# A change to a kernel

A Trainium2 kernel in raw Bass. Each change is traced through the code before it is run; then its result is given, and at the end why.

## The inputs

The reference program's inputs, by name, type and shape:

~~~text
x: float32 [4, 256, 128]
ctx_1024: float32 [4, 512, 128]
mask_BxS2_bk0: bool [4, 512]
mask_BxS2_bf1: bool [4, 512]
mask_1x1xSxS2_if1: int32 [1, 1, 256, 512]
L0_attn_W_qkv: float32 [128, 384]
L0_attn_b_qkv: float32 [384]
L0_attn_W_proj: float32 [128, 128]
L0_attn_b_proj: float32 [128]
L0_xattn_q_w: float32 [128, 128]
L0_xattn_q_b: float32 [128]
L0_xattn_kv_w: float32 [128, 256]
L0_xattn_kv_b: float32 [256]
L0_xattn_proj_w: float32 [128, 128]
L0_xattn_proj_b: float32 [128]
L0_ffn_gate_w: float32 [128, 32]
L0_ffn_shared_gate_w: float32 [128, 256]
L0_ffn_shared_up_w: float32 [128, 256]
L0_ffn_shared_down_w: float32 [256, 128]
L0_ffn_routed_gate_w: float32 [32, 128, 256]
L0_ffn_routed_up_w: float32 [32, 128, 256]
L0_ffn_routed_down_w: float32 [32, 256, 128]
L1_attn_Wqkv: float32 [384, 128]
L1_attn_Wout: float32 [128, 128]
L1_xattn_Wq: float32 [128, 128]
L1_xattn_bq: float32 [128]
L1_xattn_Wk: float32 [128, 128]
L1_xattn_bk: float32 [128]
L1_xattn_Wv: float32 [128, 128]
L1_xattn_bv: float32 [128]
L1_xattn_Wo: float32 [128, 128]
L1_xattn_bo: float32 [128]
L1_ffn_gate_w: float32 [8, 128]
L1_ffn_w1: float32 [8, 512, 128]
L1_ffn_w2: float32 [8, 128, 512]
L1_ffn_w3: float32 [8, 512, 128]
L2_attn_Wq: float32 [128, 128]
L2_attn_bq: float32 [128]
L2_attn_Wk: float32 [128, 128]
L2_attn_bk: float32 [128]
L2_attn_Wv: float32 [128, 128]
L2_attn_bv: float32 [128]
L2_attn_Wo: float32 [128, 128]
L2_attn_bo: float32 [128]
L2_xattn_gm: float32 [128]
L2_xattn_bm: float32 [128]
L2_xattn_gl: float32 [128]
L2_xattn_bl: float32 [128]
L2_xattn_Wq: float32 [128, 1024]
L2_xattn_Wk: float32 [128, 1024]
L2_xattn_Wv: float32 [128, 1024]
L2_xattn_Wo: float32 [1024, 128]
L2_ffn_gate_w: float32 [8, 128]
L2_ffn_w1: float32 [8, 128, 512]
L2_ffn_b1: float32 [8, 512]
L2_ffn_w2: float32 [8, 512, 128]
L2_ffn_b2: float32 [8, 128]
L3_attn_mask: bool [1, 1, 256, 256]
L3_attn_Wq_down: float32 [32, 128]
L3_attn_Wkv_down: float32 [32, 128]
L3_attn_Wq_up: float32 [128, 32]
L3_attn_Wk_up: float32 [128, 32]
L3_attn_Wv_up: float32 [128, 32]
L3_attn_Wout: float32 [128, 128]
L3_xattn_Wq: float32 [128, 128]
L3_xattn_bq: float32 [128]
L3_xattn_Wk: float32 [128, 128]
L3_xattn_bk: float32 [128]
L3_xattn_Wv: float32 [128, 128]
L3_xattn_bv: float32 [128]
L3_xattn_Wo: float32 [128, 128]
L3_xattn_bo: float32 [128]
L3_ffn_w1: float32 [512, 128]
L3_ffn_w2: float32 [128, 512]
~~~

## The kernel

This version passes the check below. Parts that the changes do not touch are left out, as marked.

~~~python
from contextlib import ExitStack
import numpy as np
import concourse.bass as bass
from concourse import mybir
P = 128
B, S, D = 4, 256, 128
T = B * S
NT = T // P
S2 = 512
TC = B * S2
H, HD = 16, 8
NQ = H // 4
G = B * NQ
SCALE = float(HD) ** -0.5
BIG = float(2.0 ** 100)
EPS = 1e-5
TWO_ONES = np.array([0x3F803F80], np.uint32).view(np.float32)[0]
F32 = mybir.dt.float32
BF16 = mybir.dt.bfloat16
ALU = mybir.AluOpType
ACT = mybir.ActivationFunctionType
AX = mybir.AxisListType
TERMS = 6
Q_PART = [0, 0, 0, 1, 1, 2]
K_PART = [0, 1, 2, 0, 1, 0]
STACK = HD * TERMS
HALF = 64
PAIRS = H // 2
ROWS_A = STACK + 1
ROWS_B = STACK + 4
N_SUB = 12
ATTN = [
    dict(name="L0_attn", sub=0, cross=False, maximum=True, mask=None),
    dict(name="L0_xattn", sub=1, cross=True, maximum=True, mask="row"),
    dict(name="L1_attn", sub=3, cross=False, maximum=False, mask="causal"),
    dict(name="L3_attn", sub=9, cross=False, maximum=True, mask="full"),
    dict(name="L3_xattn", sub=10, cross=True, maximum=True, mask="full"),
]
W_OF = {}
W_COLS = 0
# ... lines 41 to 46 left out
C_OF = {n: i for i, n in enumerate([
    "L0_attn_q", "L0_attn_k", "L0_xattn_q", "L0_xattn_k", "L3_xattn_q", "L3_xattn_k",
    "L1_xattn_q", "L1_xattn_k", "zero"])}
R_OF = {n: i for i, n in enumerate([
# ... lines 51 to 53 left out
class Count:
    def __init__(self, sem, totals, step=1):
        self.sem, self.totals, self.step = sem, list(totals), step
    def at(self, use, n):
        return self.step * (sum(self.totals[:use]) + n)
def program(nc, a, ctx):
    sb = lambda name, shape, dt=F32: ctx.enter_context(nc.sbuf_tensor(name, shape, dt))
    new = lambda name: ctx.enter_context(nc.semaphore(name))
    counter = lambda name, totals, step=1: Count(new(name), totals, step)
    x = sb("x", [P, NT, D])
    h = sb("h", [P, NT, D])
    hT = sb("hT", [P, T])
    ctxT = sb("ctxT", [P, TC])
    w = sb("w", [P, W_COLS * D])
    bcol = sb("bcol", [P, len(C_OF)])
    brow = sb("brow", [P, len(R_OF), D])
    ident = sb("ident", [P, P])
    identb = sb("identb", [P, P], BF16)
    qs = sb("qs", [P, G * 4 * S], BF16)
    ks = sb("ks", [P, G * 4 * S], BF16)
    probs = sb("probs", [P, 2, 4, 2 * S2])
    v = sb("v", [P, TC // P, D])
    vaug = sb("vaug", [P, 2, 4, 4, 32])
# ... lines 77 to 93 left out
    ps = ctx.enter_context(nc.psum_tensor("ps", [P, 8, 512], F32))
    scr_q = nc.dram_tensor("scr_q", [B, TERMS, D, S], BF16, kind="Internal").ap()
    scr_k = {keys: nc.dram_tensor(f"scr_k{keys}", [B, 3, D, keys], BF16, kind="Internal").ap() for keys in (S, S2)}
    mrow_raw = sb("mrow_raw", [B, S2], mybir.dt.uint8)
    mrow = sb("mrow", [B, S2], BF16)
    m3a_raw = sb("m3a_raw", [P, 2, 2, S], mybir.dt.uint8)
    m3a = sb("m3a", [P, 2, 2 * S], BF16)
    wring2 = sb("wring2", [P, 2, 1536])
    m3x_raw = wring2[:, :, :].rearrange("p s n -> p (s n)")[:, 0:4 * S2].bitcast(mybir.dt.int32)
    m3x = sb("m3x", [P, 2, 2 * S2], BF16)
    def wt(name, n=1):
        c = W_OF[name] * D
        return w[:, c:c + n * D]
    def bank(i, lo=0, hi=512):
        return ps[:, i, lo:hi]
    A = range(len(ATTN))
    kt_n = [4 if c["cross"] else 2 for c in ATTN]
    units = [(8 if c["cross"] else 4) if c["maximum"] else 2 for c in ATTN]
    a_units = [4 if c["cross"] else 2 for c in ATTN]
    chunks = [6 if c["cross"] else 4 for c in ATTN]
    vgroups = [4 if c["cross"] else 2 for c in ATTN]
    maxed = [int(c["maximum"]) for c in ATTN]
    first_in = new("first_in")
# ... lines 117 to 142 left out
    a_mm = counter("a_mm", [G * u * m for u, m in zip(a_units, maxed)])
    a_max = counter("a_max", [G * u * m for u, m in zip(a_units, maxed)])
    m_split = counter("m_split", [G * m for m in maxed])
    m_tp = counter("m_tp", [G * m for m in maxed])
# ... lines 147 to 161 left out
    def link(eng, sem, ins):
        ins.then_inc(sem, 1)
        chained[sem.name] = chained.get(sem.name, 0) + 1
        eng.wait_ge(sem, chained[sem.name])
    def made(n):
        return {6: 8, 7: 6, 8: 7}.get(n, n)
    def norm_vector(dve, n, src=x, dst=h, affine=None):
        for j in range(NT):
# ... lines 170 to 185 left out
    def norm_gpsimd(pool, n):
        pool.wait_ge(ln_var.sem, ln_var.at(made(n), 1))
        pool.tensor_tensor(rstd[:, :], veps[:, :], mhalf[:, :], ALU.pow).then_inc(ln_rstd.sem, 1)
        pool.wait_ge(ln_rstd.sem, ln_rstd.at(made(n), 1))
    def norm_tensor(pe, n, src=h, after=None):
        pe.wait_ge(ln_h.sem, ln_h.at(made(n), 1))
        if after:
            pe.wait_ge(*after)
        for j in range(NT):
            ins = pe.transpose(bank(6 + j // 4, j % 4 * P, j % 4 * P + P), src[:, j, :], ident[:, :])
            if j % 4 == 3:
                ins.then_inc(ln_tp.sem, 1)
    def norm_scalar(act, n):
        for c in range(2):
            act.wait_ge(ln_tp.sem, ln_tp.at(n, c + 1))
            act.copy(hT[:, c * 512:c * 512 + 512], bank(6 + c)).then_inc(ln_hT.sem, 1)
    def bias_gpsimd(pool, sub, n, name):
        pool.wait_ge(ln_h.sem, ln_h.at(made(n), 1))
        pool.tensor_tensor(x[:, :, :], x[:, :, :],
                           brow[:, R_OF[name], :].unsqueeze(1).to_broadcast([P, NT, D]),
                           ALU.add).then_inc(x_biased.sem, 1)
        pool.wait_ge(x_biased.sem, x_biased.at(biased.index(sub), 1))
    class Attention:
        def __init__(self, n, norm):
            c = ATTN[n]
            self.n, self.norm, self.name, self.sub = n, norm, c["name"], c["sub"]
            self.cross, self.maximum, self.mask = c["cross"], c["maximum"], c["mask"]
            self.kt, self.u, self.nch, self.nv = kt_n[n], units[n], chunks[n], vgroups[n]
            self.ua = a_units[n]
            self.turns = self.outs = self.turned_outs = self.ys = 0
            self.keys = self.kt * P
            self.low_rank = self.name == "L3_attn"
            self.kin = ctxT if self.cross else hT
            self.lag = (2 if self.cross else 3) if self.maximum else 0
            self.bias = f"{self.name}_q" in C_OF
            self.chunk_order = [0, 2, 3, 1, 4, 5] if self.cross else [0, 2, 1, 3]
        def qv(self, g, c, r, rows, lo=0, hi=S):
            at = (g // NQ * PAIRS + g % NQ * 2 + c) * S
            return qs[HALF * r:HALF * r + rows, at + lo:at + hi]
        def kv(self, g, c, r, rows, lo=0, hi=None):
            at = (g // NQ * PAIRS + g % NQ * 2 + c) * self.keys
            return ks[HALF * r:HALF * r + rows, at + lo:at + (hi or self.keys)]
        def chunk(self, i):
            return (True, i) if i < 2 else (False, i - 2)
        def project_tensor(self, pe):
            n = self.n
            if self.low_rank:
                for c in range(2):
                    pe.wait_ge(ln_hT.sem, ln_hT.at(self.norm, c + 1))
                    pe.matmul(bank(c)[0:64, :], wt("L3_down")[:, 0:64], hT[:, c * 512:c * 512 + 512],
                              start=True, stop=True).then_inc(lat_mm.sem, 1)
                for c in range(2):
                    pe.wait_ge(lat_sb.sem, lat_sb.at(0, c + 1))
            for i in self.chunk_order:
                query, c = self.chunk(i)
                if query or not self.cross:
                    pe.wait_ge(ln_hT.sem, ln_hT.at(self.norm, c + 1))
                cols = slice(c * 512, c * 512 + 512)
# ... lines 244 to 246 left out
                else:
                    lhs = wt(f"{self.name}_{'q' if query else 'k'}")
                    rhs = (hT if query else self.kin)[:, cols]
                pe.matmul(bank(i), lhs, rhs, start=True, stop=True).then_inc(proj_mm.sem, 1)
            for c in range(self.nv):
# ... lines 252 to 299 left out
        def parts(self, i):
            query, c = self.chunk(i)
            return [(qpart if query else kpart)[:, k, c * 512:c * 512 + 512] for k in range(3)]
        def project_scalar(self, act):
            n = self.n
            for at in range(self.nch + 1):
                if at < self.nch:
                    i = self.chunk_order[at]
                    act.wait_ge(proj_f.sem, proj_f.at(n, at + 1))
                    act.copy(self.parts(i)[0], tmp[:, i * 512:i * 512 + 512]).then_inc(proj_p1.sem, 1)
                if at >= 1:
                    i = self.chunk_order[at - 1]
                    act.wait_ge(proj_r.sem, proj_r.at(n, at))
                    act.copy(self.parts(i)[1], tmp[:, i * 512:i * 512 + 512]).then_inc(proj_p2.sem, 1)
        def stack_sync(self, sp):
            n = self.n
            if self.mask == "row":
                sp.wait_ge(x_done.sem, x_done.at(self.sub - 1, 1))
                for b in range(B):
                    for r in range(2):
                        row, at = HALF * r + STACK, b * PAIRS * S2
                        sp.dma_start(ks[row:row + 1, at:at + PAIRS * S2].rearrange("p (h k) -> p h k", h=PAIRS),
                                     mrow[b:b + 1, :].unsqueeze(1).to_broadcast([1, PAIRS, S2])).then_inc(mask_in.sem, 16)
            loads = {1: [0], 2: [1], 4: [2], 5: [3]} if self.cross else {1: [0, 1], 3: [2, 3]}
            for at in range(self.nch + 1):
                if at < self.nch:
                    i = self.chunk_order[at]
                    query, c = self.chunk(i)
                    for k, part in enumerate(self.parts(i)):
                        ready = (proj_p1, proj_p2, proj_p3)[k]
                        sp.wait_ge(ready.sem, ready.at(n, at + 1))
                        if query:
                            terms = [t for t in range(TERMS) if Q_PART[t] == k]
                            for b in range(2):
                                sp.dma_start(scr_q[2 * c + b, terms[0]:terms[-1] + 1].rearrange("t r n -> r t n"),
                                             part[:, b * S:(b + 1) * S].unsqueeze(1).to_broadcast([P, len(terms), S])
                                             ).then_inc(spilled[i].sem, 16)
                        elif self.cross:
                            sp.dma_start(scr_k[S2][c, k], part).then_inc(spilled[i].sem, 16)
                        else:
                            sp.dma_start(scr_k[S][2 * c:2 * c + 2, k].rearrange("b r n -> r b n"),
                                         part.rearrange("p (b n) -> p b n", b=2)).then_inc(spilled[i].sem, 16)
                for b in loads.get(at - 1, ()):
                    self.load_sync(sp, b)
        def load_sync(self, sp, b):
            n = self.n
            for query in (True, False):
                cols = S if query else self.keys
                i = b * cols // 512 + (0 if query else 2)
                sp.wait_ge(spilled[i].sem, spilled[i].at(n, 1))
                scr = scr_q[b] if query else scr_k[cols][b]
                at = slice(b * PAIRS * cols, (b + 1) * PAIRS * cols)
                for r in range(2):
                    for first, terms in (((0, TERMS),) if query else ((0, 3), (3, 2), (5, 1))):
                        row = HALF * r + first * HD
                        sp.dma_start((qs if query else ks)[row:row + terms * HD, at],
                                     scr[0:terms].rearrange("k (d r h) n -> r (k d) (h n)", d=HD, r=2)[r]
                                     ).then_inc(stacked[b].sem, 16)
        def maxima_sync(self, sp):
            if not self.maximum:
                return
            for g in range(G):
                sp.wait_ge(m_sb.sem, m_sb.at(self.n, g + 1))
                at = (g // NQ * PAIRS + g % NQ * 2) * S
                for r in range(2):
                    row = HALF * r + ROWS_A
                    sp.dma_start(qs[row:row + 3, at:at + 2 * S], mT[6 * r:6 * r + 6, g % 2, :]).then_inc(m_in[g % 4].sem, 16)
        def a_tensor(self, pe, s, a):
            n, k = self.n, s * self.ua + a
            if a == 0 and s % NQ == 0:
                pe.wait_ge(stacked[s // NQ].sem, stacked[s // NQ].at(n, 1))
            if k == 0 and n in (0, 3):
                pe.wait_ge(rows_in.sem, rows_in.at(n // 3, 4))
            if k == 0 and self.mask == "row":
                pe.wait_ge(mask_in.sem, mask_in.at(0, 2 * B))
            if k >= 2:
                pe.wait_ge(a_max.sem, a_max.at(n, k - 1))
            full = self.mask == "full"
            at = k % 2 * 2
            c, tiles = (a // 2, (a % 2,)) if self.cross else (a, (0, 1))
            if full:
                mask = m3x[:, 0, tiles[0] * S2:(tiles[0] + 1) * S2] if self.cross else m3a[:, 0, :]
                for r in range(2):
                    pe.matmul(bank(at + r), identb[:, :], mask, start=True, stop=False, skip_group_check=True)
            for i, t in enumerate(tiles):
                for r in range(2):
                    ins = pe.matmul(bank(at + r, i * self.keys, (i + 1) * self.keys),
                                    self.qv(s, c, r, ROWS_A, t * P, (t + 1) * P), self.kv(s, c, r, ROWS_A),
                                    start=not full, stop=True, skip_group_check=True)
            ins.then_inc(a_mm.sem, 1)
        def a_vector(self, dve, s, a):
            n, k = self.n, s * self.ua + a
            if a == 0 and s >= 2:
                dve.wait_ge(m_split.sem, m_split.at(n, s - 1))
            dve.wait_ge(a_mm.sem, a_mm.at(n, k + 1))
            src = ps[:, k % 2 * 2:k % 2 * 2 + 2, :]
            if self.cross:
                out = mx[:, s % 2, :].rearrange("p (c r t) -> p c t r", c=2, r=2)[:, a // 2, a % 2, :]
            else:
                out = mx[:, s % 2, 4 * a:4 * a + 4]
                src = src.rearrange("p r (t k) -> p (r t) k", t=2)
            dve.tensor_reduce(out, src, AX.X, ALU.max, negate=True).then_inc(a_max.sem, 1)
        def split_gpsimd(self, pool, s):
            n = self.n
            m, r = (t[:, s % 2, :].rearrange("p (c r t) -> p t r c", c=2, r=2) for t in (mx, mres))
            part = lambda k: mpart[:, s % 2, :, :, k, :]
            do = lambda ins: link(pool, pchain, ins)
            if s >= 2:
                pool.wait_ge(m_tp.sem, m_tp.at(n, s - 1))
            pool.wait_ge(a_max.sem, a_max.at(n, (s + 1) * self.ua))
            do(pool.tensor_copy(part(0), m))
            do(pool.tensor_tensor(r, m, part(0), ALU.subtract))
            do(pool.tensor_copy(part(1), r))
            pool.tensor_tensor(part(2), r, part(1), ALU.subtract).then_inc(m_split.sem, 1)
            pool.wait_ge(m_split.sem, m_split.at(n, s + 1))
        def turn_tensor(self, pe, s):
            n = self.n
            pe.wait_ge(m_split.sem, m_split.at(n, s + 1))
            if self.outs:
                pe.wait_ge(o_div.sem, o_div.at(n, self.outs))
            if self.turned_outs:
                pe.wait_ge(oT_sb.sem, oT_sb.at(n, self.turned_outs))
            if self.cross and self.ys:
                pe.wait_ge(y_out.sem, y_out.at(n, self.ys))
            if self.turns:
                pe.wait_ge(m_sb.sem, m_sb.at(n, self.turns))
            self.turns += 1
            for qt in range(2):
                ins = pe.transpose(bank(7).bitcast(BF16)[0:12, qt * P:(qt + 1) * P],
                                   mpart[:, s % 2, qt, :, :, :].rearrange("p r k c -> p (r k c)"), identb[:, :])
            ins.then_inc(m_tp.sem, 1)
        def turn_scalar(self, act, s):
            n = self.n
            act.wait_ge(m_tp.sem, m_tp.at(n, s + 1))
            if s >= 2:
                act.wait_ge(m_in[s % 4 - 2].sem, m_in[s % 4 - 2].at(n, (s - 2) // 4 + 1))
            act.copy(mT[0:12, s % 2, :], bank(7).bitcast(BF16)[0:12, 0:S]).then_inc(m_sb.sem, 1)
        def unit(self, u):
            return (u // 4, u % 2, u // 2 % 2 * 2) if self.cross else (u // 2, u % 2, 0)
        def b_tensor(self, pe, s, u):
            n, k = self.n, s * self.u + u
            if not self.maximum:
                self.causal_tensor(pe, s, u)
                return
            c, r, kt0 = self.unit(u)
            if u == 0:
                pe.wait_ge(m_in[s % 4].sem, m_in[s % 4].at(n, s // 4 + 1))
            if k >= 2:
                pe.wait_ge(p_exp.sem, p_exp.at(n, k - 1))
            full = self.mask == "full"
            if full:
                mask = m3x[:, 1, kt0 * S:(kt0 + 2) * S] if self.cross else m3a[:, 1, :]
                pe.matmul(bank(4 + k % 2), identb[:, :], mask, start=True, stop=False, skip_group_check=True)
            for t in range(2):
                ins = pe.matmul(bank(4 + k % 2, t * S, (t + 1) * S),
                                self.kv(s, c, r, ROWS_B, (kt0 + t) * P, (kt0 + t + 1) * P), self.qv(s, c, r, ROWS_B),
                                start=not full, stop=True, skip_group_check=True)
            ins.then_inc(b_mm.sem, 1)
        def causal_tensor(self, pe, s, u):
            n, k = self.n, s * self.u + u
            if u == 0 and s % NQ == 0:
                pe.wait_ge(stacked[s // NQ].sem, stacked[s // NQ].at(n, 1))
            if k >= 2:
                pe.wait_ge(clipped.sem, clipped.at(n, k - 1))
            for t in range(2):
                for r in range(2):
                    ins = pe.matmul(bank(k % 2 * 2 + r, t * S, S + t * P),
                                    self.kv(s, u, r, STACK, t * P, (t + 1) * P), self.qv(s, u, r, STACK, t * P),
                                    start=True, stop=True)
            ins.then_inc(b_mm.sem, 1)
        def clip_vector(self, dve, s, u):
            n, k = self.n, s * self.u + u
            dve.wait_ge(b_mm.sem, b_mm.at(n, k + 1))
            if k >= 4:
                dve.wait_ge(p_exp.sem, p_exp.at(n, k - 3))
            dve.scalar_tensor_tensor(out=clip_sb[:, k % 4, :, :], in0=ps[:, k % 2 * 2:k % 2 * 2 + 2, 0:3 * P], scalar=-10.0,
                                     in1=cap[:, :].unsqueeze(1).to_broadcast([P, 2, 3 * P]),
                                     op0=ALU.max, op1=ALU.min).then_inc(clipped.sem, 1)
        def b_scalar(self, act, s, u):
            n, k = self.n, s * self.u + u
# ... lines 480 to 493 left out
        def values_gpsimd(self, pool, s):
            n, b, quad = self.n, s // NQ, s % NQ
            if s == 0:
                pool.wait_ge(v_sb.sem, v_sb.at(n, self.nv))
            if s >= 2:
                pool.wait_ge(av_mm.sem, av_mm.at(n, s - 1))
            src = v[:, b * self.kt:(b + 1) * self.kt, quad * 4 * HD:(quad + 1) * 4 * HD]
            pool.tensor_copy(vaug[:, s % 2, 0:self.kt, :, 0:HD],
                             src.rearrange("p t (j d) -> p t j d", j=4)).then_inc(va_set.sem, 1)
            pool.wait_ge(va_set.sem, va_set.at(n, s + 1))
        def av_tensor(self, pe, s, kt):
            n = self.n
            if kt == 0:
# ... lines 507 to 509 left out
                pe.wait_ge(p_exp.sem, p_exp.at(n, (s + 1) * self.u))
            q0 = P if self.mask == "causal" and kt else 0
            for j in range(4):
                ins = pe.matmul(ps[32 * j:32 * j + 32, 6, q0:S], vaug[:, s % 2, kt, j, :],
                                probs[:, s % 2, j, kt * S:(kt + 1) * S - q0],
                                start=(kt == 0), stop=(kt == self.kt - 1), skip_group_check=True)
            if kt == self.kt - 1:
                ins.then_inc(av_mm.sem, 1)
        def o_scalar(self, act, s):
            n = self.n
            act.wait_ge(av_mm.sem, av_mm.at(n, s + 1))
            if s >= 2:
                act.wait_ge(o_tp.sem, o_tp.at(n, s - 1))
            act.copy(osb[:, s % 2, :], bank(6, 0, S)).then_inc(o_sb.sem, 1)
        def o_tensor(self, pe, s):
# ... lines 525 to 528 left out
            if s:
                pe.wait_ge(o_div.sem, o_div.at(n, s))
            if not self.maximum and self.turned_outs:
                pe.wait_ge(oT_sb.sem, oT_sb.at(n, self.turned_outs))
            if self.ys:
# ... lines 534 to 538 left out
        def div_vector(self, dve, s):
            n, quad = self.n, s % NQ
            dve.wait_ge(o_tp.sem, o_tp.at(n, s + 1))
            if quad == 0 and s:
                dve.wait_ge(oT_tp.sem, oT_tp.at(n, s // NQ))
            src = bank(7, 0, S).rearrange("p (t j c) -> p t j c", t=2, j=4)
            link(dve, dchain, dve.reciprocal(rsum[:, :].rearrange("p (t j) -> p t j", t=2), src[:, :, :, HD]))
            for t in range(2):
                ins = dve.tensor_tensor(o[:, t, quad * 4 * HD:(quad + 1) * 4 * HD].rearrange("p (j d) -> p j d", j=4),
                                        src[:, t, :, 0:HD], rsum[:, 4 * t:4 * t + 4].unsqueeze(2).to_broadcast([P, 4, HD]),
                                        ALU.mult)
            ins.then_inc(o_div.sem, 1)
        def oT_tensor(self, pe, b):
            n = self.n
            pe.wait_ge(o_div.sem, o_div.at(n, NQ * (b + 1)))
            self.turned_outs += 1
            for t in range(2):
                ins = pe.transpose(bank(7, S + t * P, S + t * P + P), o[:, t, :], ident[:, :])
            ins.then_inc(oT_tp.sem, 1)
        def oT_scalar(self, act, b):
            n = self.n
            act.wait_ge(oT_tp.sem, oT_tp.at(n, b + 1))
            if b:
                act.wait_ge(y_mm.sem, y_mm.at(n, b))
            act.copy(oT[:, :], bank(7, S, 2 * S)).then_inc(oT_sb.sem, 1)
        def y_tensor(self, pe, b):
            n = self.n
            pe.wait_ge(oT_sb.sem, oT_sb.at(n, b + 1))
            if self.turns:
                pe.wait_ge(m_sb.sem, m_sb.at(n, self.turns))
            pe.wait_ge(o_div.sem, o_div.at(n, self.outs))
            self.ys += 1
            for t in range(2):
                ins = pe.matmul(bank(7, S + t * P, S + (t + 1) * P), oT[:, t * P:(t + 1) * P], wt(f"{self.name}_o"),
                                start=True, stop=True)
            ins.then_inc(y_mm.sem, 1)
        def y_vector(self, dve, b):
            n = self.n
            dve.wait_ge(y_mm.sem, y_mm.at(n, b + 1))
            if b == 0 and self.bias:
                dve.wait_ge(x_biased.sem, x_biased.at(biased.index(self.sub), 1))
            xb = x[:, 2 * b:2 * b + 2, :]
            dve.tensor_tensor(xb, xb, bank(7, S, 2 * S).rearrange("p (t d) -> p t d", d=D),
                              ALU.add).then_inc(y_out.sem, 1)
        def order(self):
            y_at, turn_at, o_at, oT_at = (1, 3, 5, 7) if self.cross else (0, 3, 1, 2)
            for s in range(G + self.lag + 4):
                e, o, d = s - self.lag, s - self.lag - 1, s - self.lag - 2
                last = lambda g: 0 <= g < G and g % NQ == NQ - 1
                if not self.maximum:
                    for u in range(2):
                        if 0 <= e < G:
# ... lines 591 to 637 left out
        def vector(self, dve):
            for what, s, u in self.order():
                if what == "a":
                    self.a_vector(dve, s, u)
                elif what == "b" and not self.maximum:
                    self.clip_vector(dve, s, u)
                elif what == "o_tp":
                    self.div_vector(dve, s)
                elif what == "y":
                    self.y_vector(dve, s)
        def scalar(self, act):
            for what, s, u in self.order():
                if what == "b":
                    self.b_scalar(act, s, u)
                elif what == "o":
                    self.o_scalar(act, s)
                elif what == "oT":
                    self.oT_scalar(act, s)
                elif what == "turn":
                    self.turn_scalar(act, s)
        def gpsimd(self, pool):
            for what, s, u in self.order():
                if what == "b" and u == 0:
                    self.values_gpsimd(pool, s)
                if what == "split":
                    self.split_gpsimd(pool, s)
    MOES = [dict(name="L0_ffn", sub=2, experts=32, chunks=2, shared=1, choices=1, gate_at=0),
# ... lines 665 to 667 left out
    GB = 4
    groups = [-(-n // GB) for n in blocks]
    SLOTS = max(blocks) * P
    WS = 5
    ROUND = 1.5 * 2.0 ** 23
    wring = sb("wring", [P, 2, 1536])
    gatew = sb("gatew", [P, 48])
    down = sb("expert_order", [P, 33])
# ... lines 676 to 685 left out
    expert_of = sb("expert_of", [P, 1], mybir.dt.int32)
    wslot = [wring[:, 0, :], wring[:, 1, :], wring2[:, 0, :], wring2[:, 1, :], tmp[:, 0:1536]]
    xin = tmp[:, 1536:2560].rearrange("p (s k d) -> p s k d", s=2, k=GB)
    xbT = tmp[:, 2560:3584].rearrange("p (s k n) -> p s k n", s=2, k=GB)
# ... lines 690 to 697 left out
    scr_x = nc.dram_tensor("scr_x", [SLOTS, D], F32, kind="Internal").ap()
    scr_y = nc.dram_tensor("scr_y", [SLOTS, D], F32, kind="Internal").ap()
# ... lines 700 to 721 left out
    def constant_rows(sp):
        for r in range(2):
            row = HALF * r + STACK
            sp.dma_start(ks[row:row + 4, :].bitcast(F32), a["rows"]).then_inc(rows_in.sem, 16)
            sp.dma_start(qs[row:row + 1, 0:B * PAIRS * S].bitcast(F32),
                         a["rows"][1:2, 0:B * PAIRS * S // 2]).then_inc(rows_in.sem, 16)
    class Mixture:
        def __init__(self, m, norm):
            c = MOES[m]
            self.m, self.norm, self.name, self.sub = m, norm, c["name"], c["sub"]
            self.e, self.c, self.shared, self.gate_at = c["experts"], c["chunks"], c["shared"], c["gate_at"]
            self.choices, self.nb, self.ng, self.sh = c["choices"], blocks[m], groups[m], sh[m]
            self.relu = self.name == "L2_ffn"
            self.width = self.c * P
            self.packed = a[f"{self.name}_w"]
        def weights(self, r):
            w, n = wslot[r % WS], self.width
            if self.relu:
                return w[:, 0:n], None, w[:, n:2 * n], w[:, 2 * n:2 * n + self.c]
            return w[:, 0:n], w[:, n:2 * n], w[:, 2 * n:3 * n], None
        def group(self, g):
            n = min(GB, self.nb - g * GB)
            return n, slice(g * GB * P, (g * GB + n) * P)
        def x_sync(self, sp, g):
            m = self.m
            n, rows = self.group(g)
            if g >= 2:
                sp.wait_ge(x_tp.sem, x_tp.at(m, g - 1))
            sp.dma_start(xin[:, g % 2, 0:n, :], scr_x[rows, :].rearrange("(k p) d -> p k d", p=P)
                         ).then_inc(x_in[g % 2].sem, 16)
# ... lines 752 to 771 left out
        def tensor(self, pe):
            m, e = self.m, self.e
            pe.wait_ge(ln_hT.sem, ln_hT.at(self.norm, 2))
            for t in range(NT):
                ins = pe.matmul(bank(7, t * 32, t * 32 + e), hT[:, t * P:(t + 1) * P],
                                gatew[:, self.gate_at:self.gate_at + e], start=True, stop=True)
            ins.then_inc(routed_mm.sem, 1)
# ... lines 779 to 812 left out
        def shared_up_tensor(self, pe, k):
            m = self.m
            gate, up, _, _ = self.weights(0)
            c, cols = k // 2, hT[:, k % 2 * 512:k % 2 * 512 + 512]
            if k >= 2:
                pe.wait_ge(hid_sb.sem, hid_sb.at(m, k - 1))
            pe.matmul(bank(k % 2), gate[:, c * P:(c + 1) * P], cols, start=True, stop=True)
            pe.matmul(bank(2 + k % 2), up[:, c * P:(c + 1) * P], cols, start=True, stop=True).then_inc(up_mm.sem, 1)
        def shared_down_tensor(self, pe):
            m = self.m
            last = self.weights(0)[2]
            pe.wait_ge(hid_sb.sem, hid_sb.at(m, self.sh))
            for half in range(2):
                for q in range(4):
                    t = half * 4 + q
                    for c in range(self.c):
                        ins = pe.matmul(bank(4 + half, q * P, q * P + P), shid[:, c, t * P:(t + 1) * P],
                                        last[:, c * D:(c + 1) * D], start=(c == 0), stop=(c == self.c - 1))
                ins.then_inc(down_mm.sem, 1)
        def turn_tensor(self, pe, g):
            m = self.m
            pe.wait_ge(x_in[g % 2].sem, x_in[g % 2].at(m, g // 2 + 1))
            if g == 0:
                pe.wait_ge(placed.sem, placed.at(m, 1))
            else:
                pe.wait_ge(x_T.sem, x_T.at(m, g))
            for k in range(self.group(g)[0]):
                ins = pe.transpose(bank(6 + g % 2, k * P, k * P + P), xin[:, g % 2, k, :], ident[:, :])
            ins.then_inc(x_tp.sem, 1)
        def up_tensor(self, pe, b):
# ... lines 843 to 850 left out
            for c in range(self.c):
                at = slice(c * P, (c + 1) * P)
                ins = pe.matmul(bank(k % 2)[:, at], gate[:, at], cols, start=True, stop=True)
                if up is not None:
                    ins = pe.matmul(bank(2 + k % 2)[:, at], up[:, at], cols, start=True, stop=True)
            ins.then_inc(up_mm.sem, 1)
        def down_tensor(self, pe, b):
            m, last = self.m, self.weights(b + self.shared)[2]
            pe.wait_ge(hid_sb.sem, hid_sb.at(m, self.sh + b + 1))
            if b >= 2:
                pe.wait_ge(y_sb.sem, y_sb.at(m, b - 1))
            elif self.shared:
                pe.wait_ge(mixed.sem, mixed.at(m, 1))
            for c in range(self.c):
                ins = pe.matmul(bank(4 + b % 2, 0, P), hid[:, b % 2, c * P:(c + 1) * P], last[:, c * D:(c + 1) * D],
                                start=(c == 0), stop=(c == self.c - 1))
            ins.then_inc(down_mm.sem, 1)
        def turn_scalar(self, act, g):
            m = self.m
            n = self.group(g)[0]
            act.wait_ge(x_tp.sem, x_tp.at(m, g + 1))
            if g >= 2:
                act.wait_ge(up_mm.sem, up_mm.at(m, self.sh + (g - 1) * GB))
            act.copy(xbT[:, g % 2, 0:n, :].rearrange("p k n -> p (k n)"),
                     bank(6 + g % 2, 0, n * P)).then_inc(x_T.sem, 1)
# ... lines 876 to 912 left out
        def choose_vector(self, dve):
# ... lines 914 to 919 left out
            def first_of(out, src, top, scratch, topcol):
                do(dve.tensor_tensor(out, src, wide(top), ALU.is_equal))
                do(dve.tensor_tensor(scratch, out, order, ALU.mult))
                do(dve.tensor_reduce(topcol, scratch, AX.X, ALU.max))
                do(dve.tensor_tensor(out, scratch, wide(topcol), ALU.is_equal))
            dve.wait_ge(routed_mm.sem, routed_mm.at(m, 1))
            do(dve.tensor_copy(L, bank(7, 0, NT * 32).rearrange("p (t e) -> p t e", e=32)[:, :, 0:e]))
            do(dve.tensor_reduce(col(0), L, AX.X, ALU.max))
            first_of(C, L, col(0), R2, col(4))
            if self.choices == 1:
                dve.tensor_copy(chosen_b[:, :, 0:e], C).then_inc(chosen.sem, 1)
                return
            do(dve.scalar_tensor_tensor(out=R1, in0=C, scalar=-BIG, in1=L, op0=ALU.mult, op1=ALU.add))
            do(dve.tensor_reduce(col(1), R1, AX.X, ALU.max))
            first_of(R2, R1, col(1), R1, col(4))
            do(dve.tensor_tensor(col(2), col(1), col(0), ALU.subtract))
# ... lines 936 to 938 left out
        def place_vector(self, dve):
# ... lines 940 to 943 left out
            L = lg[:, :, 0:e]
# ... lines 945 to 984 left out
        def shared_vector(self, dve, k):
            m = self.m
            dve.wait_ge(act_sb.sem, act_sb.at(m, k + 1))
            dve.tensor_tensor(shid[:, k // 2, k % 2 * 512:k % 2 * 512 + 512], gated[:, k % 2, :], bank(2 + k % 2),
                              ALU.mult).then_inc(hid_sb.sem, 1)
        def vector(self, dve):
# ... lines 991 to 1004 left out
            for b in range(self.nb + 1):
                k = self.sh + b
                if b < self.nb and not self.relu:
                    if b >= 2:
                        dve.wait_ge(down_mm.sem, down_mm.at(m, self.sh // 2 + b - 1))
# ... lines 1010 to 1062 left out
    NK = S2 // H
# ... lines 1064 to 1079 left out
    class Gathered:
# ... lines 1081 to 1086 left out
        pT = tmp[:, 2 * TC + 512 + 2 * T:2 * TC + 512 + 3 * T].rearrange("p (c n) -> p c n", c=NQ)
        oT = hT
        def sync(self, sp):
            sp.wait_ge(x_done.sem, x_done.at(self.sub - 1, 1))
            sp.dma_start(self.ctxg, a["ctxT_by_head"]).then_inc(g_ctx.sem, 16)
        def order(self):
            for t in range(NT + 2):
                if t < NT:
                    yield "score", t
                if 0 <= t - 1 < NT:
                    yield "turn", t - 1
                    if (t - 1) % 2:
                        yield "sum", (t - 1) // 2
        def tensor(self, pe):
            pe.wait_ge(g_ctx.sem, 16)
            for b in range(B):
                pe.matmul(bank(b), wt("L1_xattn_k"), self.ctxg[:, b * S2:(b + 1) * S2],
                          start=True, stop=True).then_inc(g_k_mm.sem, 1)
            for t in range(B * NQ):
# ... lines 1106 to 1109 left out
            for c in range(2):
                pe.wait_ge(ln_hT.sem, ln_hT.at(self.norm, c + 1))
                pe.matmul(bank(5 + c), wt("L1_xattn_q"), hT[:, c * 512:c * 512 + 512],
                          start=True, stop=True).then_inc(g_q_mm.sem, 1)
            pe.wait_ge(g_k_sb.sem, g_k_sb.at(0, B))
            pe.wait_ge(g_q_sb.sem, g_q_sb.at(0, 2))
            pe.wait_ge(g_v_sb.sem, g_v_sb.at(0, 1))
            for what, t in self.order():
                if what == "score":
                    if t >= 2:
                        pe.wait_ge(g_s_sub.sem, g_s_sub.at(0, t - 1))
                    pe.matmul(bank(t % 2), self.qT[:, t * P:(t + 1) * P], self.kbd[:, t // 2 * S2:(t // 2 + 1) * S2],
                              start=True, stop=True).then_inc(g_s_mm.sem, 1)
                elif what == "turn":
# ... lines 1124 to 1160 left out
        def vector(self, dve):
            do = lambda ins: link(dve, dchain, ins)
            for b in range(B):
                dve.wait_ge(g_k_mm.sem, g_k_mm.at(0, b + 1))
                dve.scalar_tensor_tensor(
                    out=self.kbd[:, b * S2:(b + 1) * S2].rearrange("p (h k) -> p h k", h=H),
                    in0=bank(b).rearrange("p (h k) -> p h k", h=H), scalar=bcol[:, C_OF["L1_xattn_k"]:C_OF["L1_xattn_k"] + 1],
                    in1=bmask[:, :].unsqueeze(2).to_broadcast([P, H, NK]), op0=ALU.add, op1=ALU.mult).then_inc(g_k_sb.sem, 1)
# ... lines 1169 to 1179 left out
            for what, t in self.order():
# ... lines 1181 to 1183 left out
                if what == "score":
                    src = bank(t % 2).rearrange("p (h k) -> p h k", h=H)
                    dve.wait_ge(g_s_mm.sem, g_s_mm.at(0, t + 1))
                    do(dve.tensor_reduce(top, src, AX.X, ALU.max))
                    if t >= 2:
                        dve.wait_ge(g_tp.sem, g_tp.at(0, t - 1))
# ... lines 1190 to 1200 left out
        def gpsimd(self, pool):
            bias_gpsimd(pool, self.sub, self.norm, "L1_xattn_o")
# ... lines 1203 to 1222 left out
    class Linear:
        sub, norm, name = 6, 6, "L2_attn"
        AW = D + H
        at = np.cumsum([0, 768, 4 * 4 * D, NT * (D + H), 2 * 4 * (D + H), T, T, D + H, 8, 4 * (D + H), 2 * D])
# ... lines 1227 to 1235 left out
        o = part(at, 9).rearrange("p (s n) -> p s n", s=2)
        oT = hT
        def sync(self, sp):
            sp.wait_ge(x_done.sem, x_done.at(self.sub - 1, 1))
            sp.dma_start(self.kvmask, a["kv_mask"]).then_inc(l_in.sem, 16)
            sp.dma_start(self.trig, a["trig"]).then_inc(l_in.sem, 16)
        def order(self):
            for t in range(NT + 1):
                if t < NT:
                    yield "qkv", t
                if t:
                    yield "turn", t - 1
                    if (t - 1) % 2:
                        yield "kv", (t - 1) // 2
                        for q in (t - 2, t - 1):
                            yield "num", q
            for t in range(NT):
                yield "out", t
        def tensor(self, pe):
            for what, t in self.order():
                if what == "qkv":
                    pe.wait_ge(ln_hT.sem, ln_hT.at(self.norm, t // 4 + 1))
                    if t >= 2:
                        pe.wait_ge(l_z.sem, l_z.at(0, t - 1))
                    pe.matmul(bank(t % 2, 0, 3 * D), hT[:, t * P:(t + 1) * P], wt("L2_attn_q", 3),
                              start=True, stop=True).then_inc(l_qkv.sem, 1)
                elif what == "turn":
# ... lines 1263 to 1299 left out
        def o8(self, t):
            return h[:, t, :]
        def scalar(self, act):
            for what, t in self.order():
# ... lines 1304 to 1315 left out
        def vector(self, dve):
# ... lines 1317 to 1319 left out
            for what, t in self.order():
                z = self.z[:, t % 2, :]
                if what == "qkv":
# ... lines 1323 to 1331 left out
                    dve.wait_ge(l_z.sem, l_z.at(0, t + 1))
                    do(dve.tensor_reduce(top, qk, AX.X, ALU.max))
                    dve.tensor_tensor(qk, qk, top.unsqueeze(2).to_broadcast([P, 32, HD]),
                                      ALU.subtract).then_inc(l_sub.sem, 1)
# ... lines 1336 to 1369 left out
                elif what == "num":
# ... lines 1371 to 1380 left out
                    inv = r1[:, 4, 0:32].rearrange("p (f h) -> p f h", f=2)
                    do(dve.tensor_scalar(den, nd[:, 2:4, D:], 1e-6, None, ALU.max))
                    do(dve.reciprocal(inv, den))
                    for k in range(2):
# ... lines 1385 to 1395 left out
        def gpsimd(self, pool):
            bias_gpsimd(pool, self.sub, self.norm, "L2_attn_o")
            pool.wait_ge(l_ones.sem, l_ones.at(0, 1))
            for t in range(NT):
                pool.wait_ge(l_z.sem, l_z.at(0, t + 1))
                pool.tensor_copy(self.vx[:, t, 0:D], self.z[:, t % 2, 2 * D:3 * D]).then_inc(l_v.sem, 1)
                pool.wait_ge(l_v.sem, l_v.at(0, t + 1))
    HW = 64
    PR = H // 2
    KV = S2 + S
    KT = KV // P
    UN = B * H * 2
# ... lines 1408 to 1427 left out
    class Latents:
        sub, name = 7, "L2_xattn"
        LAG = 3
# ... lines 1431 to 1443 left out
        wkT = qsf[0:HW, 4096:6144]
        sc = wring[:, :, :].rearrange("p s n -> p (s n)").rearrange("p (s n) -> p s n", s=4)
        cols = r1[:, :, :].rearrange("p t e -> p (t e)")
        top, neg, tot, inv = cols[:, 0:4], cols[:, 4:8], cols[:, 8:12], cols[:, 12:16]
        def sync(self, sp):
            sp.wait_ge(x_done.sem, x_done.at(3, 1))
            for dst, src in ((self.ctx_tm, a["ctx"].rearrange("(t p) d -> p t d", p=P)), (self.wqT, a["L2_xattn_qT"]),
                             (self.wkT, a["L2_xattn_kT"]), (self.wo, a["L2_xattn_o"]), (self.wv, a["L2_xattn_v"]),
                             (self.mask_raw, a["mask_L2x"].unsqueeze(0).to_broadcast([P, TC]))):
                sp.dma_start(dst, src).then_inc(c_in.sem, 16)
        def order(self, late=False):
            for i in range(KT * 2):
                yield "v", i
            yield "q", 0
            for u in range(UN + self.LAG + 5):
                if u < UN:
                    if u % 4 == 2 and u // 4 + 1 < B * PR:
                        yield "q", u // 4 + 1
                    if not late:
                        yield "score", u
                t = u - self.LAG
# ... lines 1465 to 1476 left out
        def tensor(self, pe):
# ... lines 1478 to 1490 left out
            for what, i in self.order():
# ... lines 1492 to 1499 left out
                elif what == "q":
# ... lines 1501 to 1503 left out
                    for j in range(2):
                        ins = pe.matmul(bank(7, j * S, j * S + S), self.mqk[:, 2 * (i % PR) + j, :],
                                        self.kvT[:, b, S2:KV], start=True, stop=True)
                    ins.then_inc(c_q_mm.sem, 1)
                elif what == "score":
# ... lines 1509 to 1527 left out
                elif what == "sum":
# ... lines 1529 to 1532 left out
                    for t in range(KT):
                        for j in range(2):
                            ins = pe.matmul(ps[HW * j:HW * j + HW, 6, 0:S], self.v[:, t, (2 * r + j) * HW:(2 * r + j + 1) * HW],
                                            self.pT[:, i % 2, j, t, :], start=(t == 0), stop=(t == KT - 1),
                                            skip_group_check=True)
                    ins.then_inc(c_av.sem, 1)
                else:
# ... lines 1540 to 1547 left out
        def scalar(self, act):
            for half in range(2):
                for c in range(2):
                    act.wait_ge(ln_tp.sem, ln_tp.at(7 + half, c + 1))
                    act.copy(self.kvT[:, 2 * half + c, 0:S2], bank(6 + c)).then_inc(c_kvT.sem, 1)
            for i in range(4):
                act.wait_ge(c_m_mm.sem, c_m_mm.at(0, i + 1))
                act.mul(self.mqk[:, 4 * i:4 * i + 4, :].rearrange("p h n -> p (h n)"), bank(i),
                        float(HW) ** -0.5).then_inc(c_m_sb.sem, 1)
            for c in range(2):
                act.wait_ge(ln_tp.sem, ln_tp.at(10, c + 1))
                act.copy(self.kvT[:, 2 * c:2 * c + 2, S2:KV],
                         bank(6 + c).rearrange("p (b n) -> p b n", b=2)).then_inc(c_kvT.sem, 1)
            for what, i in self.order(late=True):
# ... lines 1562 to 1589 left out
        def context_vector(self, dve):
            dve.wait_ge(c_in.sem, c_in.at(0, 6))
            for half in range(2):
                c = self.ctx_tm[:, 8 * half:8 * half + 8, :]
                norm_vector(dve, 7 + half, src=c, dst=c, affine=("L2_xattn_gm", "L2_xattn_bm"))
        def context_gpsimd(self, pool):
            for n in (7, 8):
                norm_gpsimd(pool, n)
        def vector(self, dve):
            do = lambda ins: link(dve, dchain, ins)
            do(dve.memset(self.maskb[:, :, S2:KV], 0.0))
            dve.tensor_scalar(self.maskb[:, :, 0:S2], self.mask_raw.rearrange("p (b n) -> p b n", b=B), 0.0, -BIG,
                              ALU.is_equal, ALU.mult).then_inc(c_mask.sem, 1)
            norm_vector(dve, 9)
# ... lines 1604 to 1606 left out
            for what, i in self.order():
                if what == "score":
# ... lines 1609 to 1614 left out
                    dve.tensor_tensor_reduce(self.sc[:, s, :], src, self.maskb[:, b, :], 1.0, -3.0e38,
                                             ALU.add, ALU.max, self.top[:, s:s + 1]).then_inc(c_max.sem, 1)
                    dve.wait_ge(c_max.sem, c_max.at(0, i + 1))
                    dve.tensor_scalar(self.neg[:, s:s + 1], self.top[:, s:s + 1], -1.0, None,
# ... lines 1619 to 1630 left out
        def div_vector(self, dve, i):
            dve.wait_ge(c_exp.sem, c_exp.at(0, i + 1))
            if i >= 4:
                dve.wait_ge(c_div.sem, c_div.at(0, i - 3))
            link(dve, dchain, dve.reciprocal(self.inv[:, i % 4:i % 4 + 1], self.tot[:, i % 4:i % 4 + 1]))
            dve.tensor_scalar(self.sc[:, i % 4, :], self.sc[:, i % 4, :], self.inv[:, i % 4:i % 4 + 1], None,
                              ALU.mult).then_inc(c_div.sem, 1)
        def gpsimd(self, pool):
            for n in (9, 10):
                norm_gpsimd(pool, n)
# ... lines 1641 to 1655 left out
    FH = 4 * D
    ROUND = 1.5 * 2.0 ** 23
    class Ternary:
# ... lines 1659 to 1671 left out
        def sync(self, sp):
            sp.wait_ge(x_done.sem, x_done.at(self.sub - 1, 1))
            sp.dma_start(self.w1, a["L3_ffn_w1"]).then_inc(f_in.sem, 16)
            sp.dma_start(self.w2, a["L3_ffn_w2"]).then_inc(f_in.sem, 16)
        def gpsimd(self, pool):
            pass
        def col(self, i, n=1):
            return self.c[:, i:i + n]
        def tensor(self, pe):
            for k in range(2):
# ... lines 1682 to 1684 left out
            for t in range(NT):
                pe.wait_ge(f_q.sem, f_q.at(0, t + 1))
                ins = pe.transpose(bank(6).bitcast(BF16)[:, t * P:(t + 1) * P], self.hi[:, t, :], identb[:, :])
                if t % 4 == 3:
                    ins.then_inc(f_tp.sem, 1)
# ... lines 1690 to 1729 left out
        def quantize(self, do, dve, src, out, cols):
            big, inv, scale = cols
            do(dve.tensor_reduce(big, src, AX.X, ALU.max, apply_absolute_value=True))
            do(dve.tensor_scalar(big, big, EPS, None, ALU.max))
            do(dve.reciprocal(inv, big))
            do(dve.tensor_scalar(inv, inv, 127.0, None, ALU.mult))
            do(dve.tensor_scalar(scale, big, 1.0 / 127.0, None, ALU.mult))
            do(dve.tensor_scalar(src, src, inv, ROUND, ALU.mult, ALU.add))
            return dve.tensor_scalar(out, src, ROUND, None, ALU.subtract)
        def vector(self, dve):
# ... lines 1740 to 1742 left out
            for k, wgt in enumerate((self.w1, self.w2)):
# ... lines 1744 to 1749 left out
                do(dve.tensor_scalar(self.wtmp, self.wtmp, ROUND, 1.0, ALU.subtract, ALU.min))
                dve.tensor_scalar(self.wint[:, k, :], self.wtmp, -1.0, None, ALU.max).then_inc(f_wq.sem, 1)
                dve.wait_ge(f_wq.sem, f_wq.at(0, k + 1))
            for t in range(NT):
# ... lines 1754 to 1787 left out
    LOADED = 16 * 14
# ... lines 1789 to 1793 left out
        for dst, src in ((x[:, :, :], a["x"].rearrange("(t p) d -> p t d", p=P)), (ident[:, :], a["ident"]),
                         (w[:, 0:first], a["w"][:, 0:first]), (bcol[:, :], a["bcol"]), (brow[:, 0:2, :], rows[:, 0:2, :])):
            sp.dma_start(dst, src).then_inc(first_in, 16)
        constant_rows(sp)
        for dst, src in ((w[:, first:], a["w"][:, first:]), (brow[:, 2:, :], rows[:, 2:, :]),
                         (ctxT[:, :], a["ctxT"]), (tri[:, :], a["tri"]), (cap[:, :], a["cap"]),
                         (mrow_raw[:, :], a["mask_row"]), (gatew[:, :], a["gates"]),
                         (b2r[:, :], a["b2"]), (down[:, :], a["order"]), (bmask[:, :], a["bmask"]), (vmask[:, :], a["vmask"]),
                         (m3a_raw[:, :, :, :], a["mask_L3a"].rearrange("w (t p) k -> p w t k", p=P)),
                         (m3x_raw[:, 0:2 * S2].rearrange("p (t k) -> p t k", t=2), a["mask_L3x"].rearrange("(t p) k -> p t k", p=P)),
# ... lines 1804 to 1842 left out
    def masks_vector(dve):
        dve.wait_ge(loaded, LOADED)
        dve.tensor_scalar(mrow[:, :], mrow_raw[:, :], -BIG, None, ALU.mult)
        dve.tensor_scalar(m3a[:, :, :], m3a_raw[:, :, :, :].rearrange("p w t k -> p w (t k)"), 0.0, -BIG,
                          ALU.is_equal, ALU.mult)
        dve.tensor_scalar(m3x[:, :, :], m3x_raw.rearrange("p (w k) -> p w k", w=2), 0.0, -BIG,
                          ALU.is_equal, ALU.mult)
        dve.tensor_copy(trib[:, :], tri[:, :])
        link(dve, dchain, dve.memset(onesb[:, :], 1.0))
    @block.vector
    def _(dve):
        dve.wait_ge(first_in, 16 * 5)
        dve.tensor_copy(identb[:, :], ident[:, :]).then_inc(consts, 1)
        for s in range(N_SUB_RUN):
            if s != 7:
# ... lines 1858 to 1870 left out
    def _(act):
        act.wait_ge(first_in, 16 * 5)
        for s in range(N_SUB_RUN):
            if s not in (7, 11):
                norm_scalar(act, norm_of[s])
            if s in subs:
                subs[s].project_scalar(act)
                subs[s].scalar(act)
            elif s in mixtures:
                mixtures[s].scalar(act)
            elif s in others:
                others[s].scalar(act)
# ... lines 1883 to 1897 left out
CONSTS = 1
N_SUB_RUN = N_SUB
def layout(i):
# ... lines 1901 to 1906 left out
    def turned(name, m):
        if name not in narrow:
            return m
        heads = m.reshape(*m.shape[:-1], PAIRS, 2, HD)
        return np.moveaxis(heads, (-3, -2, -1), (-1, -2, -3)).reshape(m.shape)
    def put(name, m, rows=slice(0, P)):
        m = turned(name, m)
        wp[rows, W_OF[name] * D:W_OF[name] * D + m.shape[1]] = m
    def tall(m):
        return m.reshape(m.shape[0], -1, P, D).transpose(0, 2, 1, 3).reshape(m.shape[0], P, -1)
# ... lines 1917 to 1974 left out
    f["order"] = np.concatenate([np.tile(np.arange(32, 0, -1), (P, 1)), np.arange(P)[:, None]], 1).astype(np.float32)
# ... lines 1976 to 1985 left out
def kernel(**inputs):
    import concourse.bacc as bacc
    from concourse.bass_utils import run_bass_kernel_spmd
    nc = bacc.Bacc("TRN2", target_bir_lowering=False, num_devices=1)
    arrays = layout(inputs)
    a = {n: nc.dram_tensor(f"in_{n}", v.shape, mybir.dt.from_np(v.dtype), kind="ExternalInput").ap()
         for n, v in arrays.items()}
    a["out"] = nc.dram_tensor("out", (T, D), F32, kind="ExternalOutput").ap()
    with ExitStack() as ctx:
        program(nc, a, ctx)
    r = run_bass_kernel_spmd(nc, [{f"in_{n}": v for n, v in arrays.items()}], core_ids=[0])
    return r.results[0]["out"].reshape(B, S, D)
~~~

## The check

Each version is built for the chip and then run in the instruction-level simulator with its race detector on. The run must end, and the outputs must be finite and agree with the reference within bounds. A version can fail by a data race, a semaphore race, a deadlock, NaN or inf, wrong values, a read of memory that it has not written, or a refusal by the build. The simulator fills memory that was never written with NaN and refuses most reads of bytes that still belong to an earlier tile.

## Change 1, to the kernel above

~~~diff
--- before.py
+++ after.py
@@ -374,13 +374,12 @@
                 pe.wait_ge(mask_in.sem, mask_in.at(0, 2 * B))
             if k >= 2:
                 pe.wait_ge(a_max.sem, a_max.at(n, k - 1))
-            full = self.mask == "full"
+            full = self.mask == "full" and not self.cross
             at = k % 2 * 2
             c, tiles = (a // 2, (a % 2,)) if self.cross else (a, (0, 1))
             if full:
-                mask = m3x[:, 0, tiles[0] * S2:(tiles[0] + 1) * S2] if self.cross else m3a[:, 0, :]
                 for r in range(2):
-                    pe.matmul(bank(at + r), identb[:, :], mask, start=True, stop=False, skip_group_check=True)
+                    pe.matmul(bank(at + r), identb[:, :], m3a[:, 0, :], start=True, stop=False, skip_group_check=True)
             for i, t in enumerate(tiles):
                 for r in range(2):
                     ins = pe.matmul(bank(at + r, i * self.keys, (i + 1) * self.keys),
@@ -398,6 +397,15 @@
             else:
                 out = mx[:, s % 2, 4 * a:4 * a + 4]
                 src = src.rearrange("p r (t k) -> p (r t) k", t=2)
+            if self.mask == "full" and self.cross:
+                if k >= 2:
+                    dve.wait_ge(a_max.sem, a_max.at(n, k - 1))
+                for r in range(2):
+                    ins = dve.tensor_tensor_reduce(wring[:, k % 2, r * S2:(r + 1) * S2], src[:, r, :],
+                                                   m3x[:, 0, a % 2 * S2:(a % 2 + 1) * S2], 1.0, -3.0e38,
+                                                   ALU.add, ALU.max, out[:, r:r + 1])
+                ins.then_inc(a_max.sem, 1)
+                return
             dve.tensor_reduce(out, src, AX.X, ALU.max, negate=True).then_inc(a_max.sem, 1)
         def split_gpsimd(self, pool, s):
             n = self.n
@@ -407,6 +415,8 @@
             if s >= 2:
                 pool.wait_ge(m_tp.sem, m_tp.at(n, s - 1))
             pool.wait_ge(a_max.sem, a_max.at(n, (s + 1) * self.ua))
+            if self.mask == "full" and self.cross:
+                do(pool.tensor_scalar(m, m, -1.0, None, ALU.mult))
             do(pool.tensor_copy(part(0), m))
             do(pool.tensor_tensor(r, m, part(0), ALU.subtract))
             do(pool.tensor_copy(part(1), r))
~~~

### Trace

1. The diff, hunk by hunk.
 - `a_tensor`: `full` excludes cross attention, so for L3_xattn (n=4) the `m3x` mask matmul is gone and score matmuls take `start=not full`. Banks 0 to 3 and `a_mm` are touched.
 - `a_vector`: for n=4, an added wait on `a_max` and two `tensor_tensor_reduce` calls into `wring[:, k%2, r*512:(r+1)*512]` and `out[:, r:r+1]` of `mx`. One increment of `a_max` and a return follow.
 - `split_gpsimd`: for n=4, a linked in-place multiply of `m` (a view of `mx`) by -1.

2. Which configurations take the new path? `self.mask == "full"` with cross is only L3_xattn. L3_attn is full but not cross, so `full` stays True and its mask is still `m3a[:, 0, :]`, the value the old conditional chose. L0_xattn has mask "row" and keeps `tensor_reduce(..., negate=True)`.

3. Accumulation in the banks for n=4. `c, tiles = (a // 2, (a % 2,))` gives one tile; `self.keys` is 512, so `bank(at + r, 0, 512)` is written by exactly one matmul. With `full` False it has `start=True, stop=True`. Could it add to stale data? The Trainium skill's PSUM page says a first_mm matmul clears the bits of its zero region and overwrites, so each bank holds only the scores. No later matmul of the unit depends on those bits.

4. Bank reuse. PE at k=0 writes banks 0 and 1, k=1 banks 2 and 3, k=2 banks 0 and 1 after `a_max.at(4, 1)`. That value is reached only when the second reduce of k=0 completes. Does the first reduce, which has no increment, also finish by then? VectorE's queue is strict FIFO, and the increment sits on the later of two instructions in one stream; the first reads bank at+0 before the second reads bank at+1. The pair in `div_vector` has the same form, with only the last carrying `o_div`. At k=33 PE waits for 32 units, so k=31, which used the same banks, is finished. At k=63 it waits for 62, so k=61 is finished. The reads are covered.

5. Counts. `a_max` totals are G * 4 = 64 for n=4. The new path gives one increment per unit, 16*4 = 64. The early return skips the old reduce, so no double increment occurs. `a_mm` still has one increment on the last matmul.

6. Operands of the reduce. `src` is `ps[:, k%2*2 : +2, :]`, so `src[:, r, :]` is [P, 512] fp32 in PSUM. The mask slice `m3x[:, 0, a%2*512 : +512]` is [P, 512] bf16 in SBUF. Only one tensor input is in PSUM, and there are not two SBUF inputs. The output is [P, 512] fp32 in SBUF. `out` is [P, 2], indexed by r, and its slice is [P, 1] fp32. The argument order matches the Latents call: out, in0, in1, 1.0, -3.0e38, add, max, accumulator. All start at partition 0.

7. Is the mask the right one? The removed matmul used `tiles[0]*S2` with `tiles[0] = a % 2`; the new slice uses `a % 2`. For a=0,1,2,3 it picks 0,512,0,512, while `a // 2` selects head pair c. The old value was identity times mask plus score in fp32. The new value is score plus mask in VectorE's fp32. A masked key gives about -2^100 either way, and a fully masked row gives -2^100, above the seed -3.0e38. Values agree.

8. Is `m3x` visible to VectorE? It is written by VectorE in `masks_vector`, whose final `link` increments after a later memset and waits. The write is therefore finished long before sub 10. The call position is left out, but the B side of this block still needs the same tile.

9. `wring` as scratch. Slot width is 1536 and columns 0 to 1023 are used, so there is no overrun. The name is bound in `program` before the block bodies execute. Other printed users are the mixture weight slots and `Latents.sc` (sub 7). The named mixtures precede sub 9; `m3x_raw` lives in `wring2`. Could a sub-8 weight DMA or PE read still be live? At n=4, k=0 VectorE waits for `a_mm`, incremented by PE after the whole of subs 8 and 9 in its in-order stream. PE consumes those weights after their load. The tensors of the Ternary class are partly left out, but its `sync` waits for `x_done` of sub 10, which follows the attention's last y work.

10. Write after write in `wring`. At k=2 slot 0 is rewritten; the wait is `a_max.at(4, 1)`, so k=0 has completed. At k=3 the wait is for 2, covering k=1. At k=63 it is for 62, covering k=61. Within a unit r=0 and r=1 take columns 0..511 and 512..1023. Can the self-wait hang? It needs only increments from VectorE instructions already issued ahead of it, so it cannot.

11. Sign of `mx`. The old reduce stored -max, the new one stores +max. GpSimd waits for `a_max.at(n, (s+1)*4)`, so at s=0 all four units are in, at s=7 32 units, and at s=15 all 64. It then multiplies by -1 in place over `p t r c`, covering all eight columns once. `do` is `link`, which increments `pchain` and waits before `tensor_copy(part(0), m)`. `chained` counts dynamically, so the extra link shifts later targets consistently. The split then sees -max, as before.

12. Could VectorE overwrite `mx` while GpSimd now writes it? At s=2, a=0, VectorE waits for `m_split.at(n, 1)`, posted after the multiply, the copy and the subtractions of s=0. At s=15 it waits for 14, meaning split 13, the same slot. Units a=1..3 follow in queue order. Slots 0 and 1 at s=0,1 were last used by n=3's splits, whose results passed through turn, B and y before sub 10 began.

13. Is the multiply legal on GpSimd? It reads and writes SBUF fp32 only, a single-input arithmetic operation with an immediate. `m` is the same view shape that `tensor_copy` and `tensor_tensor` take there. No PSUM is involved. Space does not grow, as no buffer is added.

14. Removed ordering. No wait left with the mask matmul; `k >= 2` on `a_max` and the `stacked` wait still precede the scores. The B side still applies `m3x[:, 1, ...]` itself and receives the same three-part maxima through `mT`.

15. Weighing. No fault was found. The riskiest new access is the scratch write to `wring[:, k % 2, ...]`: its reuse is closed by `dve.wait_ge(a_max.sem, a_max.at(n, k - 1))`, and its earlier users are closed by the `a_mm` wait. Residual doubt lies in left-out lines that could place something live in `wring` at sub 10. The forecast is that the version passes.

Verdict before the run: it passes the check (chance of passing: 87 in 100).

### Result

The version passed the check. It also gave the right result on a Trainium2 chip.

## Why change 1 passed

A near version failed with a data race:

~~~text
RaceCondition: Single-core race (core 0)
WRITE(hT) without proper synchronization with prior op WRITE(hT) which is DVE instruction #1949, but this WRITE is only synchronized with DVE instructions through #1946.
Prior Instruction I-7117 : DVE TENSOR_TENSOR_REDUCE_ADD_MAX wait:S[a_mm]>=129 out=[dt.float32@hT_set:[[1024, 128], [1, 512]], dt.float32@mx_set:[[16, 128], [2, 1]]] in=[dt.float32@ps_set:[[4096, 128], [1, 512]], dt.bfloat16@m3x_set:[[2048, 128], [1, 512]], -300000000000000000000000000000000000000, 1] isa_opcode=174 verify=True op_name=TENSOR_TENSOR_REDUCE_ADD_MAX rd1_en=True subdim=0 shape=CustomDveShape.TTSS imm2=0.0 row=1 perf_max=0 stateful=False 
[cut]
~~~

From that version to this one:

~~~diff
--- before.py
+++ after.py
@@ -399,6 +399,8 @@
                 src = src.rearrange("p r (t k) -> p (r t) k", t=2)
             if self.mask == "full" and self.cross:
+                if k >= 2:
+                    dve.wait_ge(a_max.sem, a_max.at(n, k - 1))
                 for r in range(2):
-                    ins = dve.tensor_tensor_reduce(hT[:, r * S2:(r + 1) * S2], src[:, r, :],
+                    ins = dve.tensor_tensor_reduce(wring[:, k % 2, r * S2:(r + 1) * S2], src[:, r, :],
                                                    m3x[:, 0, a % 2 * S2:(a % 2 + 1) * S2], 1.0, -3.0e38,
                                                    ALU.add, ALU.max, out[:, r:r + 1])
~~~

The easiest place to break was reuse of the scratch that the two new reduces fill, in 64 units. In L3_xattn, unit k writes `wring[:, k % 2, r * S2:(r + 1) * S2]`. Units k=0 and k=1 take different slots, and r=0 and r=1 take different columns. From k=2 on, `dve.wait_ge(a_max.sem, a_max.at(n, k - 1))` orders VectorE after the increment of unit k-2: k=2 waits for unit 0, k=63 for unit 61. The `a_mm` wait just before it already implies this, because PE waits for the same `a_max` value before it computes unit k.

The near version wrote `hT[:, r * S2:(r + 1) * S2]` for every unit and lacked that wait. Its message names a prior write of `hT` by DVE instruction #1949, with waits that cover only through #1946. The prior instruction carries `a_mm>=129`. The totals before n=4 are 32+64+0+32=128, so this is unit k=0. The later write is cut from the message; it is likely the same column half in unit k=1. For k=1 the `a_mm` wait orders VectorE after PE only, because PE waits on `a_max` only from k=2 on. For later units it reaches back through PE to unit k-2, never to unit k-1, which wrote the same columns of `hT`.

The deciding rule comes from the message: program order on VectorE does not count as synchronization, so a rewrite there needs a wait or an explicit drain that covers the earlier write's completion. The Trainium skill's VectorE page says the same of a read after a write on that engine. Alternating slots move the earlier write back to unit k-2, and the waits cover that unit. The two runs change the slots and the added wait together, so they do not show that the added wait was needed. The simulator run passed, and the chip gave the right result.

The trace in hindsight. Step 10 decided it: the two slots plus the self-wait cover every rewrite, and its values for k=2, 3 and 63 recount correctly. It did not note that the `a_mm` wait already implies the self-wait through PE. Step 5's 64 increments and step 12's split 13 at s=15 also recount. Step 9 rested partly on left-out lines: only the L0_ffn entry of `MOES` is printed, so "The named mixtures precede sub 9" is not fully shown. Step 8 likewise took the position of the `masks_vector` call from outside the printed lines. Step 4's claim that the last reduce's increment covers the first is an inference from the strict FIFO queue. The pass raised no conflict on `wring`, `m3x` or the banks in the simulator, and the chip result was right.

To carry over. When a VectorE instruction gains a full-size scratch output that a loop rewrites, check that each rewrite waits on the completion of the earlier write to the same slot, even though both sit on one engine.
